# Adaptive scale and shift computed as rows and turned into columns in the setup block; second half of the first pair's normalised transpose moved into the attention block's opening step

A Trainium2 kernel in raw Bass, reviewed for correctness before it was run.

## The reference

~~~python
import numpy as np
import jax
import jax.numpy as jnp
def _softmax(x, axis=-1):
    return jax.nn.softmax(x, axis=axis)
def _gelu(x):
    return jax.nn.gelu(x, approximate=True)
def _silu(x):
    return jax.nn.silu(x)
def _sigmoid(x):
    return jax.nn.sigmoid(x)
def _layernorm(x, axis=-1, eps=1e-05):
    m = jnp.mean(x, axis=axis, keepdims=True)
    v = jnp.var(x, axis=axis, keepdims=True)
    return (x - m) / jnp.sqrt(v + eps)
def _scatter_add(tgt, idx, src, axis=0):
    return tgt.at[idx].add(src)
def _segment_sum(src, seg, n):
    return jax.ops.segment_sum(src, seg, n)
kernel_name = 'mk_cond_seq_d1_seqx_r2_598c37'
def setup_inputs(seed: int=0):
    np.random.seed(seed)
    _w = jnp.asarray
    def _rec_inputs():
        import jax
        import jax.numpy as jnp
        _rk = jax.random.key(seed)
        x = -0.0005207 + 1.001 * jax.random.normal(jax.random.fold_in(_rk, 1), (64, 128, 512), jnp.float32)
        _lenS = 128 - jax.random.randint(jax.random.fold_in(_rk, 7), (64,), 0, max(1, 128 // 4) + 1, jnp.int32)
        _lenS2 = 128 - jax.random.randint(jax.random.fold_in(_rk, 8), (64,), 0, max(1, 128 // 4) + 1, jnp.int32)
        itok_B_34_63 = jax.random.randint(jax.random.fold_in(_rk, 12), (64,), 34, 64, jnp.int32)
        fside_Bx16xSxS_0 = -1.47943e-05 + 1.00017 * jax.random.normal(jax.random.fold_in(_rk, 13), (64, 16, 128, 128), jnp.float32)
        _validS = jnp.arange(128)[None, :] < _lenS[:, None]
        _validS2 = jnp.arange(128)[None, :] < _lenS2[:, None]
        _causal = jnp.tril(jnp.ones((128, 128), dtype=bool))
        mask_Bx1xSxS_bk0 = jnp.logical_not(jnp.broadcast_to(_validS[:, None, None, :], (64, 1, 128, 128)))
        return (x, itok_B_34_63, fside_Bx16xSxS_0, mask_Bx1xSxS_bk0)
    x, itok_B_34_63, fside_Bx16xSxS_0, mask_Bx1xSxS_bk0 = _rec_inputs()
    def _L0_cond_setup():
        import jax, jax.numpy as jnp
        import numpy as np
        import math
        D_MODEL = 512
        N_HEAD = 16
        HEAD_DIM = D_MODEL // N_HEAD
        D_FF = 2048
        NUM_STEPS = 100.0
        RESCALE = 4000.0
        EPS = 1e-05
        def _sin_emb(t):
            half = D_MODEL // 2
            x = t.astype(jnp.float32) / NUM_STEPS * RESCALE
            freqs = jnp.exp(jnp.arange(half, dtype=jnp.float32) * (-math.log(10000.0) / (half - 1)))
            e = x[:, None] * freqs[None, :]
            return jnp.concatenate([jnp.sin(e), jnp.cos(e)], axis=-1)
        def _ln(x):
            m = jnp.mean(x, axis=-1, keepdims=True)
            v = jnp.var(x, axis=-1, keepdims=True)
            return (x - m) / jnp.sqrt(v + EPS)
        def _gelu2(x):
            return x * jax.nn.sigmoid(1.702 * x)
        key = jax.random.key(seed)
        ks = jax.random.split(key, 24)
        B, S, D, F = (4, 256, D_MODEL, D_FF)
        std = 0.02
        inp = {'src': jax.random.normal(ks[0], (B, S, D), dtype=jnp.float32), 'src_mask': jax.random.randint(ks[1], (B, 1, S, S), 0, 2).astype(bool), 'timestep': jax.random.randint(ks[2], (B,), 0, 100, dtype=jnp.int32), 'attention_bias': jax.random.normal(ks[3], (B, N_HEAD, S, S), dtype=jnp.float32), 'W_ada': jax.random.normal(ks[4], (D, 2 * D), dtype=jnp.float32) * std, 'b_ada': jnp.zeros((2 * D,), dtype=jnp.float32), 'Wq': jax.random.normal(ks[5], (D, D), dtype=jnp.float32) * std, 'bq': jnp.zeros((D,), dtype=jnp.float32), 'Wk': jax.random.normal(ks[6], (D, D), dtype=jnp.float32) * std, 'bk': jnp.zeros((D,), dtype=jnp.float32), 'Wv': jax.random.normal(ks[7], (D, D), dtype=jnp.float32) * std, 'bv': jnp.zeros((D,), dtype=jnp.float32), 'Wo': jax.random.normal(ks[8], (D, D), dtype=jnp.float32) * std, 'bo': jnp.zeros((D,), dtype=jnp.float32), 'W1': jax.random.normal(ks[9], (D, F), dtype=jnp.float32) * std, 'b1': jnp.zeros((F,), dtype=jnp.float32), 'W2': jax.random.normal(ks[10], (F, D), dtype=jnp.float32) * std, 'b2': jnp.zeros((D,), dtype=jnp.float32), 'g2': jnp.ones((D,), dtype=jnp.float32), 'beta2': jnp.zeros((D,), dtype=jnp.float32)}
        return inp
    _L0_cond_all = _L0_cond_setup()
    _L0_cond_in = {k: v for k, v in _L0_cond_all.items() if k in ('W_ada', 'b_ada', 'Wq', 'bq', 'Wk', 'bk', 'Wv', 'bv', 'Wo', 'bo', 'W1', 'b1', 'W2', 'b2', 'g2', 'beta2')}
    del _L0_cond_all
    return {'x': x, 'itok_B_34_63': itok_B_34_63, 'fside_Bx16xSxS_0': fside_Bx16xSxS_0, 'mask_Bx1xSxS_bk0': mask_Bx1xSxS_bk0, 'L0_cond_W_ada': _L0_cond_in['W_ada'], 'L0_cond_b_ada': _L0_cond_in['b_ada'], 'L0_cond_Wq': _L0_cond_in['Wq'], 'L0_cond_bq': _L0_cond_in['bq'], 'L0_cond_Wk': _L0_cond_in['Wk'], 'L0_cond_bk': _L0_cond_in['bk'], 'L0_cond_Wv': _L0_cond_in['Wv'], 'L0_cond_bv': _L0_cond_in['bv'], 'L0_cond_Wo': _L0_cond_in['Wo'], 'L0_cond_bo': _L0_cond_in['bo'], 'L0_cond_W1': _L0_cond_in['W1'], 'L0_cond_b1': _L0_cond_in['b1'], 'L0_cond_W2': _L0_cond_in['W2'], 'L0_cond_b2': _L0_cond_in['b2'], 'L0_cond_g2': _L0_cond_in['g2'], 'L0_cond_beta2': _L0_cond_in['beta2']}
def reference(x, itok_B_34_63, fside_Bx16xSxS_0, mask_Bx1xSxS_bk0, L0_cond_W_ada, L0_cond_b_ada, L0_cond_Wq, L0_cond_bq, L0_cond_Wk, L0_cond_bk, L0_cond_Wv, L0_cond_bv, L0_cond_Wo, L0_cond_bo, L0_cond_W1, L0_cond_b1, L0_cond_W2, L0_cond_b2, L0_cond_g2, L0_cond_beta2):
    import jax
    import jax.numpy as jnp
    def _L0_cond_ref(src, src_mask, timestep, attention_bias, W_ada, b_ada, Wq, bq, Wk, bk, Wv, bv, Wo, bo, W1, b1, W2, b2, g2, beta2):
        import jax, jax.numpy as jnp
        import numpy as np
        import math
        D_MODEL = 512
        N_HEAD = 16
        HEAD_DIM = D_MODEL // N_HEAD
        D_FF = 2048
        NUM_STEPS = 100.0
        RESCALE = 4000.0
        EPS = 1e-05
        def _sin_emb(t):
            half = D_MODEL // 2
            x = t.astype(jnp.float32) / NUM_STEPS * RESCALE
            freqs = jnp.exp(jnp.arange(half, dtype=jnp.float32) * (-math.log(10000.0) / (half - 1)))
            e = x[:, None] * freqs[None, :]
            return jnp.concatenate([jnp.sin(e), jnp.cos(e)], axis=-1)
        def _ln(x):
            m = jnp.mean(x, axis=-1, keepdims=True)
            v = jnp.var(x, axis=-1, keepdims=True)
            return (x - m) / jnp.sqrt(v + EPS)
        def _gelu2(x):
            return x * jax.nn.sigmoid(1.702 * x)
        B, S, D = src.shape
        emb = jax.nn.silu(_sin_emb(timestep)) @ W_ada + b_ada
        scale, shift = jnp.split(emb[:, None, :], 2, axis=-1)
        x = _ln(src) * (1.0 + scale) + shift
        q = (x @ Wq + bq).reshape(B, S, N_HEAD, HEAD_DIM).transpose(0, 2, 1, 3)
        k = (x @ Wk + bk).reshape(B, S, N_HEAD, HEAD_DIM).transpose(0, 2, 1, 3)
        v = (x @ Wv + bv).reshape(B, S, N_HEAD, HEAD_DIM).transpose(0, 2, 1, 3)
        scores = jnp.einsum('bhqd,bhkd->bhqk', q / math.sqrt(HEAD_DIM), k)
        scores = scores + attention_bias
        scores = jnp.where(src_mask, -jnp.inf, scores.astype(jnp.float32))
        probs = jax.nn.softmax(scores, axis=-1).astype(v.dtype)
        ctx = jnp.einsum('bhqk,bhkd->bhqd', probs, v)
        ctx = ctx.transpose(0, 2, 1, 3).reshape(B, S, D)
        x = x + (ctx @ Wo + bo)
        h = _ln(x) * g2 + beta2
        ff = _gelu2(h @ W1 + b1) @ W2 + b2
        return x + ff
    x = _L0_cond_ref(x, mask_Bx1xSxS_bk0, itok_B_34_63, fside_Bx16xSxS_0, L0_cond_W_ada, L0_cond_b_ada, L0_cond_Wq, L0_cond_bq, L0_cond_Wk, L0_cond_bk, L0_cond_Wv, L0_cond_bv, L0_cond_Wo, L0_cond_bo, L0_cond_W1, L0_cond_b1, L0_cond_W2, L0_cond_b2, L0_cond_g2, L0_cond_beta2)
    return x
_drawn_inputs = setup_inputs
def setup_inputs(seed=0):
    import zlib
    import numpy as np
    out = dict(_drawn_inputs(seed))
    spreads = {'L0_cond_b_ada': (0.0, 0.1),
     'L0_cond_bq': (0.0, 0.8),
     'L0_cond_bk': (0.0, 0.8),
     'L0_cond_bv': (0.0, 0.1),
     'L0_cond_bo': (0.0, 0.1),
     'L0_cond_b1': (0.0, 0.1),
     'L0_cond_b2': (0.0, 0.1),
     'L0_cond_g2': (1.0, 0.2),
     'L0_cond_beta2': (0.0, 0.36)}
    factors = {'L0_cond_Wq': 8.0, 'L0_cond_Wk': 8.0}
    for name, (base, spread) in spreads.items():
        noise = np.random.default_rng([zlib.crc32(name.encode()), seed]).standard_normal(out[name].shape)
        drawn = base * np.exp(spread * noise) if base else spread * noise
        out[name] = jnp.asarray(drawn.astype(out[name].dtype))
    for name, factor in factors.items():
        out[name] = (out[name] * factor).astype(out[name].dtype)
    return out
~~~

## The kernel before

This version passed the check below.

Parts that the change does not touch are left out, as marked.

~~~python
import math
from collections import namedtuple
from contextlib import ExitStack
import numpy as np
import concourse.bass as bass
from concourse import mybir
F32 = mybir.dt.float32
F32R = mybir.dt.float32r
I32 = mybir.dt.int32
U8 = mybir.dt.uint8
ACT = mybir.ActivationFunctionType
ALU = mybir.AluOpType
P = 128
EPS = 1e-5
NUM_STEPS, RESCALE = 100.0, 4000.0
LOWEST = -3.0e38
ROUND = 1.5 * 2.0**23
TWO_PI = 2.0 * math.pi
PI_A = 6.28125
PI_B = float(np.float32(np.round((TWO_PI - PI_A) * 2**20) / 2**20))
PI_C = TWO_PI - PI_A - PI_B
DMA = 16
def at_least(eng, sem, count):
    if isinstance(count, int) and count <= 0:
        return
    eng.wait_ge(sem, count)
def variance(dve, st, part, mean, ve, stats_ok, done, var_ready, n, rows):
    even, odd, half = st[:, :, 0:3], st[:, :, 3:6], rows // 2
    at_least(dve, *stats_ok)
    dve.tensor_tensor(part[:, 0, :], even[:, :, 1], odd[:, :, 1], ALU.subtract)
    dve.tensor_tensor(part[:, 1, :], even[:, :, 2], odd[:, :, 2], ALU.add)
    dve.tensor_tensor(part[:, 2, :], even[:, :, 1], odd[:, :, 1], ALU.add).then_inc(done, 1)
    at_least(dve, done, n * 3 + 1)
    dve.tensor_tensor(part[:, 3, :], part[:, 0, :], part[:, 0, :], ALU.mult)
    dve.tensor_scalar(mean, part[:, 2, :], 0.5, None, ALU.mult).then_inc(done, 1)
    at_least(dve, done, n * 3 + 2)
    dve.scalar_tensor_tensor(out=part[:, 0, :], in0=part[:, 3, :], scalar=half / 2.0, in1=part[:, 1, :],
                             op0=ALU.mult, op1=ALU.add).then_inc(done, 1)
    at_least(dve, done, n * 3 + 3)
    dve.tensor_scalar(ve, part[:, 0, :], 1.0 / rows, EPS, ALU.mult, ALU.add).then_inc(var_ready, 1)
def split(dve, hi, lo, of, hi_sem, done, n):
    dve.tensor_copy(hi, of).then_inc(hi_sem, 1)
    at_least(dve, hi_sem, n + 1)
    dve.tensor_tensor(lo, of, hi.bitcast(F32), ALU.subtract).then_inc(done, 1)
class FirstNorm:
    def __init__(self, nc, ctx, x, ident, psX):
        sb = lambda name, shape, dt=F32: ctx.enter_context(nc.sbuf_tensor(name, shape, dt))
        sem = lambda name: ctx.enter_context(nc.semaphore(name))
        B, _, DM = x.shape
# ... lines 50 to 61 left out
    def load(self, sp, q):
        at_least(sp, self.xn_ready, q * 2)
        sp.dma_start(self.xin[:, :, :], self.rows[:, bass.ds(q * 2, 2), :]).then_inc(self.x_in, DMA)
    def statistics(self, dve, q):
        at_least(dve, self.x_in, (q + 1) * DMA)
# ... lines 67 to 81 left out
    def transpose(self, pe, q, b):
        at_least(pe, self.xn_ready, q * 2 + (b + 1))
        at_least(pe, self.xt_copied, q * 2 + b)
        for c in range(self.CH):
            last = pe.transpose(self.psX[:, c, :], self.xn[:, b, c * P:(c + 1) * P], self.ident[:, :])
        last.then_inc(self.xt_done, 1)
    def copy(self, act, q, b):
        at_least(act, self.xt_done, q * 2 + (b + 1))
        at_least(act, self.x_split, q * 2 + b)
        at = bass.ds(q * 2 + b, 1)
        for c in range(self.CH):
            last = act.activation(self.xTf[:, c, :], self.psX[:, c, :], ACT.Identity,
                                  scale=self.adaT[:, c, at], bias=self.adaT[:, self.CH + c, at])
        last.then_inc(self.xt_copied, 1)
    def split(self, dve, q, b):
        at_least(dve, self.xt_copied, q * 2 + (b + 1))
        at_least(dve, self.q_done, q * 4)
        at = slice(b * P, (b + 1) * P)
        split(dve, self.xT[0][:, :, at], self.xT[1][:, :, at], self.xTf[:, :, :], self.x_hi, self.x_split, q * 2 + b)
def setup_block(nc, d, w, norm, ada_rows, bq_s, bk_c, bv_bc, kbd, raw_o, wo_in):
    B, DM = d["x"].shape[0], d["x"].shape[2]
    HALF, CH, HD = DM // 2, DM // P, DM // 16
    assert 2 * B == P
    ident = norm.ident
    with ExitStack() as ctx:
        sb = lambda name, shape, dt=F32: ctx.enter_context(nc.sbuf_tensor(name, shape, dt))
        sem = lambda name: ctx.enter_context(nc.semaphore(name))
        names = "vkq"
        raw = [sb(f"raw_{n}", [P, CH, DM]) for n in names]
        split_w = [w["qkvo".index(n)] for n in names]
        w_ada = sb("w_ada", [P, CH, 2 * DM])
        b_ada = sb("b_ada", [P, 2 * CH])
        bo_bc = sb("bo_bc", [B, DM])
        bq_raw = sb("bq_raw", [P, CH])
        t_int = sb("t_int", [P, 1], I32)
        col = sb("col", [P, 8])
        quarter = sb("quarter", [P, 2])
        q_hi = sb("q_hi", [P, 1], F32R)
        freqs, angle, turns, rest = (sb(n, [P, HALF]) for n in ("freqs", "angle", "turns", "rest"))
        emb, expm, gate = (sb(n, [P, HALF]) for n in ("emb", "expm", "gate"))
        embT = sb("embT", [P, 2, CH // 2, B])
        rows = sb("rows", [B, 2 * DM])
        psT = ctx.enter_context(nc.psum_tensor("psT", [P, CH // 2, 2 * B], F32))
        psA = ctx.enter_context(nc.psum_tensor("psA", [P, 2 * CH, B], F32))
        psR = ctx.enter_context(nc.psum_tensor("psR", [B, 2, DM], F32))
        small_in, ada_in, bias_in, w_in = sem("small_in"), sem("ada_in"), sem("row_bias_in"), [sem(f"w_in{i}") for i in range(3)]
        zeroed, ident_ok, gate_ok, sin_ok, exp_ok = sem("zeroed"), sem("ident_ok"), sem("gate_ok"), sem("sin_ok"), sem("exp_ok")
        quarter_ok, rest_ok, chain, gate_turned, embT_ok, ada_done, ada_ok, rows_turned, rows_ok, rows_out, w_hi = (
            sem("quarter_ok"), sem("rest_ok"), sem("chain"), sem("gate_turned"), sem("embT_ok"), sem("ada_done"),
            sem("ada_ok"), sem("rows_turned"), sem("rows_ok"), sem("rows_out"), sem("w_hi"))
        block = ctx.enter_context(nc.Block())
        @block.sync
        def _(sp):
            for half in (slice(0, B), slice(B, 2 * B)):
                sp.dma_start(t_int[half, :], d["t"].rearrange("(b a) -> b a", a=1)).then_inc(small_in, DMA)
            sp.dma_start(freqs[:, :], d["freqs"].rearrange("(a f) -> a f", a=1).to_broadcast([P, HALF])).then_inc(small_in, DMA)
            norm.load(sp, 0)
            sp.dma_start(w_ada[:, :, :], d["W_ada"].rearrange("(c p) n -> p c n", p=P)).then_inc(ada_in, DMA)
            with nc.allow_non_contiguous_dma(reason="bias columns"):
                for t, name in ((b_ada, "b_ada"), (bq_raw, "bq"), (bk_c, "bk")):
                    sp.dma_start(t[:, :], d[name].rearrange("(c p) -> p c", p=P)).then_inc(bias_in, DMA)
            for i, n in enumerate(names):
                sp.dma_start(raw[i][:, :, :], d["W" + n].rearrange("(c p) n -> p c n", p=P)).then_inc(w_in[i], DMA)
                if i == 0:
                    sp.dma_start(bo_bc[:, :], d["bo"].rearrange("(a f) -> a f", a=1).to_broadcast([B, DM])).then_inc(bias_in, DMA)
                    sp.dma_start(bv_bc[:, :], d["bv"].rearrange("(a f) -> a f", a=1).to_broadcast([P, DM])).then_inc(bias_in, DMA)
            sp.dma_start(raw_o[:, :, :], d["Wo"].rearrange("(c p) n -> p c n", p=P)).then_inc(wo_in, DMA)
            sp.wait_ge(rows_ok, 2)
            sp.dma_start(ada_rows, rows[:, :]).then_inc(rows_out, DMA)
            sp.wait_ge(rows_out, DMA)
        @block.gpsimd
        def _(pool):
            for a in range(2):
                for c, unit in enumerate((1.0, TWO_PI)):
                    pool.memset(quarter[a * B:(a + 1) * B, c:c + 1], 0.25 * unit * a).then_inc(quarter_ok, 1)
            pool.wait_ge(quarter_ok, 4)
            pool.memset(norm.expo[:, :], -0.5).then_inc(quarter_ok, 1)
            pool.memset(ident[:, :], 0.0).then_inc(ident_ok, 1)
            pool.wait_ge(ident_ok, 1)
            pool.affine_select(out=ident[:, :], in_=ident[:, :], compare_op=ALU.not_equal, fill=1.0,
                               base=0, pattern=[[-1, P]], channel_multiplier=1).then_inc(ident_ok, 1)
            pool.wait_ge(quarter_ok, 5)
            norm.root(pool, 0)
            for t in kbd:
                pool.memset(t[:, :, :, :, :].bitcast(F32), 0.0).then_inc(zeroed, 1)
            pool.wait_ge(zeroed, len(kbd))
        @block.scalar
        def _(act):
            def high(i):
                act.wait_ge(w_in[i], DMA)
                act.activation(split_w[i][0][:, :, :], raw[i][:, :, :], ACT.Copy).then_inc(w_hi, 1)
            act.wait_ge(rest_ok, 1)
            act.activation(emb[:, :], rest[:, :], ACT.Sin).then_inc(sin_ok, 1)
            act.wait_ge(sin_ok, 1)
            act.activation(expm[:, :], emb[:, :], ACT.Exp, scale=-1.0).then_inc(exp_ok, 1)
            high(0)
            act.wait_ge(ada_ok, 2)
            norm.copy(act, 0, 0)
            high(1)
            norm.copy(act, 0, 1)
            high(2)
        @block.tensor
        def _(pe):
            pe.wait_ge(ident_ok, 2)
            pe.wait_ge(gate_ok, 1)
            for c in range(CH // 2):
                last = pe.transpose(psT[:, c, :], gate[:, c * P:(c + 1) * P], ident[:, :])
            last.then_inc(gate_turned, 1)
            norm.transpose(pe, 0, 0)
            pe.wait_ge(embT_ok, 1)
            pe.wait_ge(ada_in, DMA)
            for n in range(2 * CH):
                for c in range(CH):
                    last = pe.matmul(psA[:, n, :], w_ada[:, c, n * P:(n + 1) * P], embT[:, c // 2, c % 2, :],
                                     start=(c == 0), stop=(c == CH - 1))
            last.then_inc(ada_done, 1)
            pe.wait_ge(ada_ok, 2)
            for n in range(2 * CH):
                last = pe.transpose(psR[:, n // CH, n % CH * P:(n % CH + 1) * P], norm.adaT[:, n, :], ident[:, :])
            last.then_inc(rows_turned, 1)
            norm.transpose(pe, 0, 1)
        @block.vector
        def _(dve):
            count = [0]
            def then(ins):
                count[0] += 1
                ins.then_inc(chain, 1)
                dve.wait_ge(chain, count[0])
            def low(i):
                dve.wait_ge(w_hi, i + 1)
                dve.tensor_tensor(split_w[i][1][:, :, :], raw[i][:, :, :], split_w[i][0][:, :, :].bitcast(F32), ALU.subtract)
            dve.wait_ge(small_in, 3 * DMA)
            then(dve.tensor_copy(col[:, 0:1], t_int[:, :]))
            then(dve.tensor_scalar(col[:, 1:2], col[:, 0:1], 1.0 / NUM_STEPS, None, ALU.mult))
            then(dve.tensor_copy(q_hi[:, :], col[:, 1:2]))
            then(dve.tensor_tensor(col[:, 2:3], col[:, 1:2], q_hi[:, :].bitcast(F32), ALU.subtract))
            then(dve.scalar_tensor_tensor(out=col[:, 3:4], in0=q_hi[:, :].bitcast(F32), scalar=-NUM_STEPS,
                                          in1=col[:, 0:1], op0=ALU.mult, op1=ALU.add))
            then(dve.scalar_tensor_tensor(out=col[:, 4:5], in0=col[:, 2:3], scalar=-NUM_STEPS,
                                          in1=col[:, 3:4], op0=ALU.mult, op1=ALU.add))
            then(dve.scalar_tensor_tensor(out=col[:, 5:6], in0=col[:, 4:5], scalar=1.0 / NUM_STEPS,
                                          in1=col[:, 1:2], op0=ALU.mult, op1=ALU.add))
            then(dve.tensor_scalar(col[:, 6:7], col[:, 5:6], RESCALE, None, ALU.mult))
            then(dve.tensor_scalar(angle[:, :], freqs[:, :], col[:, 6:7], None, ALU.mult))
            k, r = turns[:, :], rest[:, :]
            dve.wait_ge(quarter_ok, 5)
            then(dve.tensor_scalar(k, angle[:, :], 1.0 / TWO_PI, quarter[:, 0:1], ALU.mult, ALU.add))
            then(dve.tensor_scalar(k, k, ROUND, None, ALU.add))
            then(dve.tensor_scalar(k, k, ROUND, None, ALU.subtract))
            then(dve.scalar_tensor_tensor(out=r, in0=k, scalar=-PI_A, in1=angle[:, :], op0=ALU.mult, op1=ALU.add))
            then(dve.scalar_tensor_tensor(out=r, in0=k, scalar=-PI_B, in1=r, op0=ALU.mult, op1=ALU.add))
            then(dve.scalar_tensor_tensor(out=r, in0=k, scalar=-PI_C, in1=r, op0=ALU.mult, op1=ALU.add))
            then(dve.tensor_scalar(r, r, quarter[:, 1:2], None, ALU.add))
            dve.tensor_scalar(r, r, 3.1415925, -3.1415925, ALU.min, ALU.max).then_inc(rest_ok, 1)
            norm.statistics(dve, 0)
            dve.wait_ge(exp_ok, 1)
            then(dve.tensor_scalar(expm[:, :], expm[:, :], 1.0, None, ALU.add))
            then(dve.reciprocal(expm[:, :], expm[:, :]))
            dve.tensor_tensor(gate[:, :], emb[:, :], expm[:, :], ALU.mult).then_inc(gate_ok, 1)
            for b in range(2):
                norm.normalize(dve, 0, b)
            dve.wait_ge(gate_turned, 1)
            dve.tensor_copy(embT[:, :, :, :], psT[:, :, :].rearrange("p c (a b) -> p a c b", a=2)).then_inc(embT_ok, 1)
            low(0)
            dve.wait_ge(bias_in, 5 * DMA)
            dve.tensor_scalar(bq_s[:, :], bq_raw[:, :], HD ** -0.5, None, ALU.mult)
            dve.wait_ge(ada_done, 1)
            column = lambda half: b_ada[:, half].unsqueeze(2).to_broadcast([P, CH, B])
            scale, shift = slice(0, CH), slice(CH, 2 * CH)
            dve.scalar_tensor_tensor(out=norm.adaT[:, scale, :], in0=psA[:, scale, :], scalar=1.0, in1=column(scale),
                                     op0=ALU.add, op1=ALU.add).then_inc(ada_ok, 1)
            dve.tensor_tensor(norm.adaT[:, shift, :], psA[:, shift, :], column(shift), ALU.add).then_inc(ada_ok, 1)
            dve.wait_ge(rows_turned, 1)
            dve.tensor_copy(rows[:, 0:DM], psR[:, 0, :]).then_inc(rows_ok, 1)
            dve.tensor_tensor(rows[:, DM:], psR[:, 1, :], bo_bc[:, :], ALU.add).then_inc(rows_ok, 1)
            norm.split(dve, 0, 0)
            low(1)
            norm.split(dve, 0, 1)
            low(2)
Stages = namedtuple("Stages", "attn prev proj turn norm start")
def stages(p, pairs):
    there = lambda q: 0 <= q < pairs
    return Stages(there(p), there(p - 1), there(p + 1), p >= 0 and there(p + 1), there(p + 2), p == -1)
def attention_block(nc, d, w, norm, ada_rows, resid, psD, bq_s, bk_c, bv_bc, kbd, raw_o, wo_in):
    B, S, DM = d["x"].shape
    H = d["bias"].shape[1]
    HD, CH = DM // H, DM // P
    HG = P // HD
    G = H // HG
    PAIRS, SLOTS = B // 2, 2 * G
    wq, wk, wv, wo = w
    with ExitStack() as ctx:
        sb = lambda name, shape, dt=F32: ctx.enter_context(nc.sbuf_tensor(name, shape, dt))
        sem = lambda name: ctx.enter_context(nc.semaphore(name))
# ... lines 276 to 290 left out
        psS = [ctx.enter_context(nc.psum_tensor(f"psS{i}", [P, HG, S], F32)) for i in range(2)]
        psP = [ctx.enter_context(nc.psum_tensor(f"psP{i}", [P, HG, P], F32)) for i in range(2)]
        psC = ctx.enter_context(nc.psum_tensor("psC", [P, G, P], F32))
        adab_in = sem("adab_in")
        bias_in = [sem(f"bias_in{b}") for b in range(2)]
        kbd_in = [sem(f"kbd_in{b}") for b in range(2)]
        r_out = [sem(f"r_out{b}") for b in range(2)]
# ... lines 298 to 300 left out
        q_copied, q_hi, q_split = sem("q_copied"), sem("q_hi"), sem("q_split")
        q_done, res_ready, xT, ident = norm.q_done, norm.res_ready, norm.xT, norm.ident
        mask_in = [sem(f"mask_in{b}") for b in range(2)]
        neg_ready = [sem(f"neg_ready{b}") for b in range(2)]
# ... lines 305 to 308 left out
        ctx_hi, ctx_split, o_done, r_ready = sem("ctx_hi"), sem("ctx_split"), sem("o_done"), sem("r_ready")
        block = ctx.enter_context(nc.Block())
        bias_rows = d["bias"].rearrange("b h q k -> q b h k")
        mask_rows = d["mask"].rearrange("b a q k -> q b (a k)")
# ... lines 313 to 323 left out
        def _(sp):
            def load_bias(q, b):
                at_least(sp, score_ready, (q - 1) * SLOTS + (G * b + G))
                for half in (slice(0, H // 2), slice(H // 2, H)):
                    sp.dma_start(bias[:, b, half, :], bias_rows[:, bass.ds(q * 2 + b, 1), half, :]).then_inc(bias_in[b], DMA)
                sp.dma_start(mask[:, b, :], mask_rows[:, bass.ds(q * 2 + b, 1), :]).then_inc(mask_in[b], DMA)
            def spread_k(q, b):
                at_least(sp, k_split, q * G + G)
                at_least(sp, qk_done, (q - 1) * SLOTS + (G * b + G))
                for j in range(HG):
                    rows = slice(HD * j, HD * j + HD)
                    sp.dma_start(kbd[b][rows, :, :, j, :].bitcast(F32), kT[rows, :, :, b * P:(b + 1) * P].bitcast(F32)).then_inc(kbd_in[b], DMA)
            def store(q, b):
                at_least(sp, r_ready, q * 2 + (b + 1))
                sp.dma_start(r_rows[:, bass.ds(q * 2 + b, 1), :], rout[:, b, :]).then_inc(r_out[b], DMA)
            def step(p, u, on):
# ... lines 340 to 344 left out
                if on.proj:
                    at_least(sp, res_ready, p * 2 + 2)
                    sp.dma_start(adab[:, :, :], ada_rows[bass.ds(p * 2 + 2, 2), :].unsqueeze(0)
                                 .to_broadcast([P, 2, 2 * DM])).then_inc(adab_in, DMA)
                if on.prev:
                    store(p - 1, 0)
# ... lines 351 to 359 left out
        def _(pool):
            def add_mask(q, b, g):
# ... lines 362 to 364 left out
                pool.tensor_tensor(bias[:, b, heads, :], bias[:, b, heads, :],
                                   mneg[:, b, :].unsqueeze(1).to_broadcast([P, HG, S]), ALU.add).then_inc(bias_ready[b], 1)
            def normalize_p(t, i):
                at_least(pool, rinv_ready, t + 1)
                pool.tensor_tensor(s[:, i, :, :], s[:, i, :, :], rinv[:, i, :].unsqueeze(2).to_broadcast([P, HG, S]),
                                   ALU.mult).then_inc(prob_ready, 1)
            def residual(q, u, b, prev):
# ... lines 372 to 376 left out
                at_least(pool, res_half, q * 2 + (b + 1))
                pool.tensor_tensor(xres[:, u, b, :], xres[:, u, b, :], adab[:, b, DM:], ALU.add).then_inc(res_ready, 1)
            def step(p, u, on):
                for n in range(SLOTS):
                    b, g = n // G, n % G
                    if on.attn and n or on.prev and n == 0:
                        normalize_p(p * SLOTS + n - 1, (g - 1) % 2)
                    if g == 0 and on.attn:
                        add_mask(p, b, G - 1)
                    if g and b == 0 and on.attn:
                        add_mask(p, 1, g - 1)
                    if g and b == 1 and on.proj:
                        add_mask(p + 1, 0, g - 1)
                    if n in (3, 5) and on.proj:
                        residual(p + 1, 1 - u, n // 4, on.prev)
                    if n == 6 and on.norm:
# ... lines 393 to 395 left out
        def _(act):
            def copy_k(q, g):
                at_least(act, k_done, q * G + (g + 1))
                at_least(act, k_split, q * G + (g - 1))
                act.activation(kf[:, g % 2, :], psD[g % 2][:, 0:2 * P], ACT.Identity,
                               bias=bk_c[:, g:g + 1]).then_inc(k_copied, 1)
            def copy_q(q, g):
                at_least(act, q_done, q * G + (g + 1))
                at_least(act, q_split, q * G + (g - 1))
                act.activation(qf[:, g % 2, :], psD[(g + 1) % 2 if g < 2 else 1][:, 0:2 * P], ACT.Identity,
                               bias=bq_s[:, g:g + 1], scale=HD ** -0.5).then_inc(q_copied, 1)
            def copy_pT(t, i):
                at_least(act, pt_done, t + 1)
                at_least(act, pv_done, t - 1)
                act.activation(pT[:, i, :, :], psP[i][:, :, :], ACT.Copy).then_inc(pt_copied, 1)
            def exps(t, g):
                at_least(act, nmax_ready, t + 1)
                for j in range(HG):
                    last = act.activation(s[:, g % 2, j, :], s[:, g % 2, j, :], ACT.Exp,
                                          bias=nmx[:, g % 2, j:j + 1], accum_out=sums[:, g % 2, j:j + 1])
                last.then_inc(exp_done, 1)
            def step(p, u, on):
                for n in range(SLOTS):
                    b, g = n // G, n % G
                    t = p * SLOTS + n
                    if n < 2 and on.prev or n >= 2 and on.attn:
                        copy_pT(t - 2, g % 2)
                    if on.turn and n < 2:
                        norm.copy(act, p + 1, n)
                    if on.start and n == 4:
                        act.wait_ge(wo_in, DMA)
                        act.activation(wo[0][:, :, :], raw_o[:, :, :], ACT.Copy).then_inc(wo_hi, 1)
                    if on.proj and n in (2, 3):
                        copy_k(p + 1, 2 * n - 4)
                    if on.proj and n in (5, 6):
                        copy_q(p + 1, 2 * n - 10)
                    if on.attn:
                        exps(t, g)
                    if on.proj and n in (2, 3):
                        copy_k(p + 1, 2 * n - 3)
                    if on.proj and n in (5, 7):
                        copy_q(p + 1, n - 4)
            run(act, step)
        @block.vector
        def _(dve):
            def split_k(q, g):
                at_least(dve, k_copied, q * G + (g + 1))
                at_least(dve, kbd_in[1], q * (HG * DMA))
                split(dve, kT[:, 0, g, :], kT[:, 1, g, :], kf[:, g % 2, :], k_hi, k_split, q * G + g)
            def split_q(q, g):
                at_least(dve, q_copied, q * G + (g + 1))
                at_least(dve, qk_done, (q - 1) * SLOTS + (G + g + 1))
                split(dve, qT[0][:, g, :], qT[1][:, g, :], qf[:, g % 2, :], q_hi, q_split, q * G + g)
            def add_bv(q, u, b):
                at_least(dve, v_done, q * 2 + (b + 1))
                at_least(dve, pv_done, (q - 2) * SLOTS + (G * b + G))
                dve.tensor_tensor(v[:, u, b, :], psD[1 - b][:, :], bv_bc[:, :], ALU.add).then_inc(v_ready, 1)
            def scores(p, t, b, g):
                at_least(dve, qk_done, t + 1)
                at_least(dve, bias_ready[b], p * G + (g + 1))
                at_least(dve, pt_done, t - 1)
                dve.tensor_tensor(s[:, g % 2, :, :], psS[g % 2][:, :, :], bias[:, b, HG * g:HG * g + HG, :],
                                  ALU.add).then_inc(score_ready, 1)
                at_least(dve, score_ready, t + 1)
                dve.tensor_reduce(mx[:, g % 2, :], s[:, g % 2, :, :], mybir.AxisListType.X, ALU.max).then_inc(max_done, 1)
# ... lines 461 to 470 left out
            def context(q, b):
                at_least(dve, pv_done, q * SLOTS + (G * b + G))
                at_least(dve, o_done, q * 2 + b)
                split(dve, cT[0][:, :, :], cT[1][:, :, :], psC[:, :, :], ctx_hi, ctx_split, q * 2 + b)
            def add_residual(q, u, b):
                at_least(dve, o_done, q * 2 + (b + 1))
                at_least(dve, res_ready, q * 2 + (b + 1))
                at_least(dve, r_out[b], q * DMA)
                dve.tensor_tensor(rout[:, b, :], psD[0][:, :], xres[:, u, b, :], ALU.add).then_inc(r_ready, 1)
            def step(p, u, on):
                for n in range(SLOTS):
                    b, g = n // G, n % G
                    t = p * SLOTS + n
                    if on.attn and n or on.prev and n == 0:
                        invert(t - 1, (g - 1) % 2)
                    if n == 0 and on.attn:
                        split_q(p, 3)
                    if n == 1 and on.prev:
                        add_residual(p - 1, 1 - u, 0)
                    if n == 2 and on.proj:
                        add_bv(p + 1, 1 - u, 0)
                    if n == 5 and on.prev:
                        add_residual(p - 1, 1 - u, 1)
                    if on.attn:
                        scores(p, t, b, g)
                    if n == 0 and on.attn:
                        negate_mask(p, 1)
                    if n == 4 and on.proj:
                        negate_mask(p + 1, 0)
                    if n < 2 and on.turn:
                        norm.split(dve, p + 1, n)
                    if n == 4 and on.start:
                        dve.wait_ge(wo_hi, 1)
                        dve.tensor_tensor(wo[1][:, :, :], raw_o[:, :, :], wo[0][:, :, :].bitcast(F32),
                                          ALU.subtract).then_inc(wo_split, 1)
                    if n == 2 and on.prev:
                        context(p - 1, 1)
                    if n == 6 and on.attn:
                        context(p, 0)
                    if on.proj:
                        for gg in {3: (0, 1), 4: (2, 3)}.get(n, ()):
                            split_k(p + 1, gg)
                        for gg in {5: (0,), 6: (1,), 7: (2,)}.get(n, ()):
                            split_q(p + 1, gg)
                    if n == 5 and on.norm:
                        norm.statistics(dve, p + 2)
                    if n == 7 and on.norm:
                        norm.normalize(dve, p + 2, 0)
                    if n == 7 and on.proj:
                        add_bv(p + 1, 1 - u, 1)
                    if n == 7 and on.norm:
# ... lines 522 to 524 left out
        def _(pe):
# ... lines 526 to 530 left out
            def qk(p, t, b, g):
# ... lines 532 to 534 left out
                if b == 0:
                    at_least(pe, q_split, p * G + (g + 1))
                at = slice(b * P, (b + 1) * P)
                three(psS[g % 2][:, :, :], [x[:, g, at] for x in qT], [kbd[b][:, i, g, :, :] for i in range(2)],
                      True, True).then_inc(qk_done, 1)
            def transpose_p(t, i):
                at_least(pe, prob_ready, t + 1)
                at_least(pe, pt_copied, t - 1)
                for j in range(HG):
                    last = pe.transpose(psP[i][:, j, :], s[:, i, j, :], ident[:, :])
                last.then_inc(pt_done, 1)
            def pv(q, t, u, b, g):
# ... lines 547 to 550 left out
                for j in range(HG):
                    h = HG * g + j
                    last = pe.matmul(psC[HD * j:HD * j + HD, g, :], v[:, u, b, h * HD:(h + 1) * HD],
                                     pT[:, g % 2, j, :], start=True, stop=True, tile_position=(0, HD * j))
                last.then_inc(pv_done, 1)
            def project_v(q, b, chunks):
                if chunks[0] == 0:
                    at_least(pe, norm.x_split, q * 2 + (b + 1))
                at = slice(b * P, (b + 1) * P)
                for c in chunks:
                    last = three(psD[1 - b][:, :], [x[:, c, at] for x in xT], [m[:, c, :] for m in wv],
# ... lines 562 to 572 left out
                at_least(pe, ctx_split, q * 2 + (b + 1))
                for c in range(CH):
                    last = three(psD[0][:, :], [x[:, c, :] for x in cT], [m[:, c, :] for m in wo], c == 0, c == CH - 1)
                last.then_inc(o_done, 1)
            def dense(p, n, on):
                q = p + 1
                if n == 0:
                    if on.turn:
                        norm.transpose(pe, q, 0)
                    if on.prev:
                        if on.attn:
                            at_least(pe, v_ready, p * 2 + 2)
                        else:
                            at_least(pe, r_ready, p * 2 - 2)
                        project_o(p - 1, 0)
                    if on.turn:
                        norm.transpose(pe, q, 1)
                if n == 1 and on.proj:
                    at_least(pe, q_copied, p * G + G)
                    project_v(q, 0, range(CH))
                if n == 2 and on.proj:
                    if on.prev:
                        at_least(pe, r_ready, p * 2 - 1)
                    else:
                        at_least(pe, v_ready, p * 2 + 2)
                    project_t(q, 0, wk, 0, k_done)
                    at_least(pe, v_ready, q * 2 + 1)
                    project_t(q, 1, wk, 1, k_done)
                if n == 3 and on.proj:
                    at_least(pe, k_copied, q * G + 1)
                    project_t(q, 2, wk, 0, k_done)
                    at_least(pe, k_copied, q * G + 2)
                    project_t(q, 3, wk, 1, k_done)
                if n == 4 and on.prev:
                    if on.proj:
                        at_least(pe, k_copied, q * G + 3)
                    else:
                        at_least(pe, r_ready, p * 2 - 1)
                    project_o(p - 1, 1)
                if n == 5 and on.proj:
                    at_least(pe, k_copied, q * G + 4)
                    project_t(q, 0, wq, 1, q_done)
# ... lines 615 to 618 left out
                    project_t(q, 1, wq, 0, q_done)
                if n == 6 and on.proj:
                    at_least(pe, q_copied, q * G + 1)
                    project_t(q, 2, wq, 1, q_done)
                    at_least(pe, q_copied, q * G + 2)
                    project_v(q, 1, range(CH // 2))
                if n == 7 and on.proj:
                    project_v(q, 1, range(CH // 2, CH))
                    at_least(pe, q_copied, q * G + 3)
# ... lines 628 to 630 left out
            def step(p, u, on):
                for n in range(SLOTS):
# ... lines 633 to 636 left out
                    dense(p, n, on)
                    if on.attn and n or on.prev and n == 0:
                        transpose_p(t - 1, (g - 1) % 2)
                    if n == 1 and on.prev:
# ... lines 641 to 646 left out
def feed_block(nc, d, resid, ident, out):
    B, S, DM = d["x"].shape
    FF = d["W1"].shape[1]
    CH, J = DM // P, FF // P
    NB = 4
    GROUPS, ROWS = B // NB, NB * P
    with ExitStack() as ctx:
        sb = lambda name, shape, dt=F32: ctx.enter_context(nc.sbuf_tensor(name, shape, dt))
        sem = lambda name: ctx.enter_context(nc.semaphore(name))
# ... lines 656 to 667 left out
        psH = [ctx.enter_context(nc.psum_tensor(f"psH{i}", [P, ROWS], F32)) for i in range(2)]
        psY = [ctx.enter_context(nc.psum_tensor(f"psY{i}", [P, DM], F32)) for i in range(NB)]
        psX = [ctx.enter_context(nc.psum_tensor(f"psX2{i}", [P, CH, P], F32)) for i in range(2)]
# ... lines 671 to 683 left out
        NORM_AT = (6, 8, 10, 12)
# ... lines 685 to 693 left out
        def _(sp):
# ... lines 695 to 710 left out
            with nc.allow_non_contiguous_dma(reason="columns of biases and gains"):
                sp.dma_start(g2_c[:, :], d["g2"].rearrange("(c p) -> p c", p=P)).then_inc(cols_in, DMA)
                sp.dma_start(be_c[:, :], d["beta2"].rearrange("(c p) -> p c", p=P)).then_inc(cols_in, DMA)
                sp.dma_start(b1_c[:, :], d["b1"].rearrange("(c p) -> p c", p=P)).then_inc(cols_in, DMA)
            sp.dma_start(b2_bc[:, :], d["b2"].rearrange("(a f) -> a f", a=1).to_broadcast([P, DM])).then_inc(rows_in, DMA)
            run(sp, group)
            for i in range(2):
                sp.wait_ge(y_out[i], GROUPS // 2 * NB * DMA)
        @block.gpsimd
        def _(pool):
            def prepare(n, u):
                at_least(pool, var_ready, n + 1)
                pool.tensor_tensor(rstd[:, :], ve[:, :], expo[:, :], ALU.pow).then_inc(rstd_ready, 1)
                for b in range(NB):
                    at_least(pool, hn_ready, n * NB + (b + 1))
                    pool.tensor_tensor(r[:, u, b, :], r[:, u, b, :], b2_bc[:, :], ALU.add).then_inc(b2_added, 1)
            def group(n, u, first, more):
                if more:
# ... lines 729 to 735 left out
        def _(act):
# ... lines 737 to 749 left out
            def split_raw(j):
                act.wait_ge(w_in[j % 2], 2 * DMA * (j // 2 + 1))
                act.activation(w1[0][:, :, j * P:(j + 1) * P], raw1[:, j % 2, :, :], ACT.Copy).then_inc(w_hi, 1)
                act.activation(w2[0][:, j, :], raw2[:, j % 2, :], ACT.Copy).then_inc(w_hi, 1)
            def group(n, u, first, more):
                for j in range(J):
# ... lines 756 to 767 left out
        def _(dve):
# ... lines 769 to 797 left out
            def split_raw(j):
                dve.wait_ge(w_hi, 2 * j + 2)
                dve.tensor_tensor(w1[1][:, :, j * P:(j + 1) * P], raw1[:, j % 2, :, :],
                                  w1[0][:, :, j * P:(j + 1) * P].bitcast(F32), ALU.subtract)
                dve.tensor_tensor(w2[1][:, j, :], raw2[:, j % 2, :], w2[0][:, j, :].bitcast(F32),
                                  ALU.subtract).then_inc(w_ready, 1)
            def finish(n, u):
                at_least(dve, down_done, n * J + J)
                at_least(dve, b2_added, n * NB + NB)
                for b in range(NB):
                    dve.tensor_tensor(r[:, u, b, :], psY[b][:, :], r[:, u, b, :], ALU.add).then_inc(y_ready, 1)
            def group(n, u, first, more):
                for j in range(J):
# ... lines 811 to 873 left out
def layer(nc, d, out):
    B, S, DM = d["x"].shape
    CH, H = DM // P, d["bias"].shape[1]
    assert S == P and DM == 4 * P and H == 16 and B % 4 == 0
    resid = nc.dram_tensor("resid", [B, S, DM], F32, kind="Internal").ap()
    ada_rows = nc.dram_tensor("ada_rows", [B, 2 * DM], F32, kind="Internal").ap()
    with ExitStack() as whole:
        ident = whole.enter_context(nc.sbuf_tensor("ident", [P, P], F32))
        with ExitStack() as ctx:
            sb = lambda name, shape, dt=F32: ctx.enter_context(nc.sbuf_tensor(name, shape, dt))
# ... lines 884 to 886 left out
            raw_o, wo_in = sb("raw_o", [P, CH, DM]), ctx.enter_context(nc.semaphore("wo_in"))
            psX = ctx.enter_context(nc.psum_tensor("psX", [P, CH, P], F32))
            psD = [ctx.enter_context(nc.psum_tensor(f"psD{i}", [P, DM], F32)) for i in range(2)]
# ... lines 890 to 893 left out
_INS = {"x": "x", "t": "itok_B_34_63", "bias": "fside_Bx16xSxS_0", "mask": "mask_Bx1xSxS_bk0"} | {
    n: f"L0_cond_{n}" for n in ("W_ada", "b_ada", "Wq", "bq", "Wk", "bk", "Wv", "bv", "Wo", "bo",
                                "W1", "b1", "W2", "b2", "g2", "beta2")}
def kernel(**inputs):
# ... lines 898 to 906 left out
    for name, a in arrays.items():
        d[name[3:]] = nc.dram_tensor(name, a.shape, mybir.dt.from_np(a.dtype), kind="ExternalInput").ap()
    out = nc.dram_tensor("out", arrays["in_x"].shape, F32, kind="ExternalOutput").ap()
# ... lines 910 to 913 left out
~~~

## The change

The conditioning product now takes the embedding as the stationary operand and `W_ada` as the moving one, so eight 512-wide matmuls replace thirty-two 64-wide ones and give the rows directly. Eight transposes then turn those rows into the columns that `norm.copy` needs. The weight splits are issued together before the conditioning result is awaited. Batch 1 of the first pair is transposed, copied and split in attention step `p == -1` instead of in setup.

~~~diff
--- before.py
+++ after.py
@@ -109,9 +109,9 @@
         names = "vkq"
         raw = [sb(f"raw_{n}", [P, CH, DM]) for n in names]
         split_w = [w["qkvo".index(n)] for n in names]
         w_ada = sb("w_ada", [P, CH, 2 * DM])
-        b_ada = sb("b_ada", [P, 2 * CH])
+        b_ada = sb("b_ada", [B, 2 * DM])
         bo_bc = sb("bo_bc", [B, DM])
         bq_raw = sb("bq_raw", [P, CH])
         t_int = sb("t_int", [P, 1], I32)
         col = sb("col", [P, 8])
@@ -119,17 +119,18 @@
         q_hi = sb("q_hi", [P, 1], F32R)
         freqs, angle, turns, rest = (sb(n, [P, HALF]) for n in ("freqs", "angle", "turns", "rest"))
         emb, expm, gate = (sb(n, [P, HALF]) for n in ("emb", "expm", "gate"))
         embT = sb("embT", [P, 2, CH // 2, B])
+        ada = sb("ada", [B, 2 * DM])
         rows = sb("rows", [B, 2 * DM])
         psT = ctx.enter_context(nc.psum_tensor("psT", [P, CH // 2, 2 * B], F32))
-        psA = ctx.enter_context(nc.psum_tensor("psA", [P, 2 * CH, B], F32))
-        psR = ctx.enter_context(nc.psum_tensor("psR", [B, 2, DM], F32))
+        psA = ctx.enter_context(nc.psum_tensor("psA", [B, 2, DM], F32))
+        psC = ctx.enter_context(nc.psum_tensor("psC_ada", [P, 2 * CH, B], F32))
         small_in, ada_in, bias_in, w_in = sem("small_in"), sem("ada_in"), sem("row_bias_in"), [sem(f"w_in{i}") for i in range(3)]
         zeroed, ident_ok, gate_ok, sin_ok, exp_ok = sem("zeroed"), sem("ident_ok"), sem("gate_ok"), sem("sin_ok"), sem("exp_ok")
-        quarter_ok, rest_ok, chain, gate_turned, embT_ok, ada_done, ada_ok, rows_turned, rows_ok, rows_out, w_hi = (
+        quarter_ok, rest_ok, chain, gate_turned, embT_ok, ada_done, ada_ok, ada_turned, adaT_ok, rows_ok, rows_out, w_hi = (
             sem("quarter_ok"), sem("rest_ok"), sem("chain"), sem("gate_turned"), sem("embT_ok"), sem("ada_done"),
-            sem("ada_ok"), sem("rows_turned"), sem("rows_ok"), sem("rows_out"), sem("w_hi"))
+            sem("ada_ok"), sem("ada_turned"), sem("adaT_ok"), sem("rows_ok"), sem("rows_out"), sem("w_hi"))
         block = ctx.enter_context(nc.Block())
         @block.sync
         def _(sp):
             for half in (slice(0, B), slice(B, 2 * B)):
@@ -137,13 +138,14 @@
             sp.dma_start(freqs[:, :], d["freqs"].rearrange("(a f) -> a f", a=1).to_broadcast([P, HALF])).then_inc(small_in, DMA)
             norm.load(sp, 0)
             sp.dma_start(w_ada[:, :, :], d["W_ada"].rearrange("(c p) n -> p c n", p=P)).then_inc(ada_in, DMA)
             with nc.allow_non_contiguous_dma(reason="bias columns"):
-                for t, name in ((b_ada, "b_ada"), (bq_raw, "bq"), (bk_c, "bk")):
+                for t, name in ((bq_raw, "bq"), (bk_c, "bk")):
                     sp.dma_start(t[:, :], d[name].rearrange("(c p) -> p c", p=P)).then_inc(bias_in, DMA)
             for i, n in enumerate(names):
                 sp.dma_start(raw[i][:, :, :], d["W" + n].rearrange("(c p) n -> p c n", p=P)).then_inc(w_in[i], DMA)
                 if i == 0:
+                    sp.dma_start(b_ada[:, :], d["b_ada"].rearrange("(a f) -> a f", a=1).to_broadcast([B, 2 * DM])).then_inc(bias_in, DMA)
                     sp.dma_start(bo_bc[:, :], d["bo"].rearrange("(a f) -> a f", a=1).to_broadcast([B, DM])).then_inc(bias_in, DMA)
                     sp.dma_start(bv_bc[:, :], d["bv"].rearrange("(a f) -> a f", a=1).to_broadcast([P, DM])).then_inc(bias_in, DMA)
             sp.dma_start(raw_o[:, :, :], d["Wo"].rearrange("(c p) n -> p c n", p=P)).then_inc(wo_in, DMA)
             sp.wait_ge(rows_ok, 2)
@@ -173,14 +175,12 @@
             act.wait_ge(rest_ok, 1)
             act.activation(emb[:, :], rest[:, :], ACT.Sin).then_inc(sin_ok, 1)
             act.wait_ge(sin_ok, 1)
             act.activation(expm[:, :], emb[:, :], ACT.Exp, scale=-1.0).then_inc(exp_ok, 1)
-            high(0)
-            act.wait_ge(ada_ok, 2)
+            for i in range(3):
+                high(i)
+            act.wait_ge(adaT_ok, 1)
             norm.copy(act, 0, 0)
-            high(1)
-            norm.copy(act, 0, 1)
-            high(2)
         @block.tensor
         def _(pe):
             pe.wait_ge(ident_ok, 2)
             pe.wait_ge(gate_ok, 1)
@@ -189,18 +189,18 @@
             last.then_inc(gate_turned, 1)
             norm.transpose(pe, 0, 0)
             pe.wait_ge(embT_ok, 1)
             pe.wait_ge(ada_in, DMA)
-            for n in range(2 * CH):
+            for h in range(2):
                 for c in range(CH):
-                    last = pe.matmul(psA[:, n, :], w_ada[:, c, n * P:(n + 1) * P], embT[:, c // 2, c % 2, :],
+                    last = pe.matmul(psA[:, h, :], embT[:, c // 2, c % 2, :], w_ada[:, c, h * DM:(h + 1) * DM],
                                      start=(c == 0), stop=(c == CH - 1))
-            last.then_inc(ada_done, 1)
-            pe.wait_ge(ada_ok, 2)
-            for n in range(2 * CH):
-                last = pe.transpose(psR[:, n // CH, n % CH * P:(n % CH + 1) * P], norm.adaT[:, n, :], ident[:, :])
-            last.then_inc(rows_turned, 1)
-            norm.transpose(pe, 0, 1)
+                last.then_inc(ada_done, 1)
+            for c in range(2 * CH):
+                if c % CH == 0:
+                    pe.wait_ge(ada_ok, c // CH + 1)
+                last = pe.transpose(psC[:, c, :], ada[:, c * P:(c + 1) * P], ident[0:B, 0:B])
+            last.then_inc(ada_turned, 1)
         @block.vector
         def _(dve):
             count = [0]
             def then(ins):
@@ -241,24 +241,23 @@
             for b in range(2):
                 norm.normalize(dve, 0, b)
             dve.wait_ge(gate_turned, 1)
             dve.tensor_copy(embT[:, :, :, :], psT[:, :, :].rearrange("p c (a b) -> p a c b", a=2)).then_inc(embT_ok, 1)
-            low(0)
             dve.wait_ge(bias_in, 5 * DMA)
             dve.tensor_scalar(bq_s[:, :], bq_raw[:, :], HD ** -0.5, None, ALU.mult)
+            for i in range(3):
+                low(i)
             dve.wait_ge(ada_done, 1)
-            column = lambda half: b_ada[:, half].unsqueeze(2).to_broadcast([P, CH, B])
-            scale, shift = slice(0, CH), slice(CH, 2 * CH)
-            dve.scalar_tensor_tensor(out=norm.adaT[:, scale, :], in0=psA[:, scale, :], scalar=1.0, in1=column(scale),
+            dve.scalar_tensor_tensor(out=ada[:, 0:DM], in0=psA[:, 0, :], scalar=1.0, in1=b_ada[:, 0:DM],
                                      op0=ALU.add, op1=ALU.add).then_inc(ada_ok, 1)
-            dve.tensor_tensor(norm.adaT[:, shift, :], psA[:, shift, :], column(shift), ALU.add).then_inc(ada_ok, 1)
-            dve.wait_ge(rows_turned, 1)
-            dve.tensor_copy(rows[:, 0:DM], psR[:, 0, :]).then_inc(rows_ok, 1)
-            dve.tensor_tensor(rows[:, DM:], psR[:, 1, :], bo_bc[:, :], ALU.add).then_inc(rows_ok, 1)
+            dve.wait_ge(ada_done, 2)
+            dve.tensor_tensor(ada[:, DM:], psA[:, 1, :], b_ada[:, DM:], ALU.add).then_inc(ada_ok, 1)
+            dve.wait_ge(ada_turned, 1)
+            dve.tensor_copy(norm.adaT[:, :, :], psC[:, :, :]).then_inc(adaT_ok, 1)
+            dve.wait_ge(ada_ok, 2)
+            dve.tensor_copy(rows[:, 0:DM], ada[:, 0:DM]).then_inc(rows_ok, 1)
+            dve.tensor_tensor(rows[:, DM:], ada[:, DM:], bo_bc[:, :], ALU.add).then_inc(rows_ok, 1)
             norm.split(dve, 0, 0)
-            low(1)
-            norm.split(dve, 0, 1)
-            low(2)
 Stages = namedtuple("Stages", "attn prev proj turn norm start")
 def stages(p, pairs):
     there = lambda q: 0 <= q < pairs
     return Stages(there(p), there(p - 1), there(p + 1), p >= 0 and there(p + 1), there(p + 2), p == -1)
@@ -419,9 +418,9 @@
                     b, g = n // G, n % G
                     t = p * SLOTS + n
                     if n < 2 and on.prev or n >= 2 and on.attn:
                         copy_pT(t - 2, g % 2)
-                    if on.turn and n < 2:
+                    if on.turn and n < 2 or on.start and n == 1:
                         norm.copy(act, p + 1, n)
                     if on.start and n == 4:
                         act.wait_ge(wo_in, DMA)
                         act.activation(wo[0][:, :, :], raw_o[:, :, :], ACT.Copy).then_inc(wo_hi, 1)
@@ -496,9 +495,9 @@
                     if n == 0 and on.attn:
                         negate_mask(p, 1)
                     if n == 4 and on.proj:
                         negate_mask(p + 1, 0)
-                    if n < 2 and on.turn:
+                    if n < 2 and on.turn or n == 1 and on.start:
                         norm.split(dve, p + 1, n)
                     if n == 4 and on.start:
                         dve.wait_ge(wo_hi, 1)
                         dve.tensor_tensor(wo[1][:, :, :], raw_o[:, :, :], wo[0][:, :, :].bitcast(F32),
@@ -584,9 +583,9 @@
                             at_least(pe, v_ready, p * 2 + 2)
                         else:
                             at_least(pe, r_ready, p * 2 - 2)
                         project_o(p - 1, 0)
-                    if on.turn:
+                    if on.proj:
                         norm.transpose(pe, q, 1)
                 if n == 1 and on.proj:
                     at_least(pe, q_copied, p * G + G)
                     project_v(q, 0, range(CH))
~~~

## The check

The check is the build for the chip, then a run in the instruction-level simulator with its race detector on. The run must end, and the outputs must be finite and agree with the reference within bounds. The ways it can end:

A. it passes
B. a data race: two accesses to the same memory (SBUF, PSUM or DRAM) that nothing orders, a PSUM bank conflict among them
C. a semaphore race: a wait that different increments can meet, or an increment or clear that is not ordered with a wait and can change what the wait sees
D. deadlock or hang: instructions wait on each other for ever, whether the build finds the cycle, the simulator stops, or the run times out
E. NaN or inf turns up in an output or on the way
F. wrong values: finite, but they differ from the reference by more than the check allows
G. a read of memory that was never written or still holds another tile's data, or an access out of bounds
H. the build refuses the kernel: no space, an operand or instruction that the hardware rules do not allow, or a check of the builder such as low-precision accumulation
I. the chip stops the program with an error

## The review, before the run

**Conditioning matmul.** `pe.matmul(psA[:, h, :], embT[:, c // 2, c % 2, :], w_ada[:, c, h * DM:(h + 1) * DM], ...)` has K=128, M=64, N=512. The output is [64, 512] and fills one bank. The chunk order is unchanged: sine or cosine half `c // 2`, block `c % 2`, against row chunk `c` of `W_ada`.

**PSUM placement.** `psX` and `psD` hold three banks. `psT` is a 1 KiB tensor, `psA` is two banks and `psC_ada` is one, so at most seven banks are used. The PSUM page of the Trainium skill says one matmul output must lie inside one bank. `psA[:, h, :]` therefore needs `psT` to be padded to a bank. The old 64- and 128-column outputs never tested this. It is the least trusted place, because the allocator is not shown.

**`psA` hand-over.** `ada_done` rises once per `h`. The vector engine waits for 1, reads half 0, waits for 2 and reads half 1. Given bank alignment, the read of half 0 and the write of half 1 touch different banks.

**`ada`.** The vector engine writes two disjoint column halves and increments `ada_ok` for each. The tensor engine waits for `c // CH + 1`, which is 1 at c=0 and 2 at c=4, so every transpose reads finished columns. The vector engine waits for `ada_ok` 2 before it copies to `rows`.

**Transposes.** `ada[:, c * P:(c + 1) * P]` is [64, 128], the identity is `ident[0:B, 0:B]`, and the output is [128, 64] in fp32. Eight of them fill `psC` exactly and nothing accumulates. `ada_turned` gates the copy to `norm.adaT`, and `adaT_ok` gates the scalar engine.

**Values.** The scale half gets 1 plus bias, and the shift half gets bias. `rows` adds `bo` to the shift half only, as before.

**DMA counts.** `bias_in` receives bq, bk, b_ada, bo and bv. That is five DMAs against `5 * DMA`. `b_ada` is now [64, 1024], broadcast like `bo_bc`.

**Setup liveness.** The scalar engine's three `high` calls wait only on weight DMAs, so the vector engine's three `low` calls cannot form a cycle with `adaT_ok`. The twelve semaphore names match twelve values. No use of `psR` or `rows_turned` remains.

**SBUF.** The setup locals come to about 62 KiB per partition. The visible uses in the attention block imply about 77 KiB of locals over the same outer tensors, so setup is not the peak.

**Moved half, p = -1, q = 0.**
- Tensor engine, n=0: `on.proj` is true and `on.turn` false, so only `norm.transpose(pe, 0, 1)` runs. It needs `xn_ready` 2 and `xt_copied` 1, both reached in setup.
- Scalar engine, n=1: the copy needs `xt_done` 2 and `x_split` 1, so `psX` is full and `xTf` is free.
- Vector engine, n=1: the split needs `xt_copied` 2, and `x_hi` reaches 2.
- For p ≥ 0, `on.proj` equals `on.turn`, so the transpose is not duplicated or dropped.

**Readers of `xT`.** `project_v(0, 0)` waits for `x_split` 1 and reads columns 0 to 127, while the split writes 128 to 255. `project_t` at n=2 reads both halves, and its body is left out. In later steps the split of batch 1 also sits at n=1 of the same step. The waits visible before its first call (`r_ready`, `v_ready`) do not cover that split, so the version that passed must order it in lines left out, likely by a wait on `x_split` of `q * 2 + 2` there. With q=0 that would be 2, which would protect the new path too.

**Overwrite of `xn`.** `norm.normalize(dve, 1, ...)` at n=7 follows the vector engine's wait for `xt_copied` 2, so both transposes have finished reading.

**Deadlock at p = -1.** The chain is transpose, copy, split, `project_t`, `copy_k`. Each link comes earlier in its own engine's program than anything depending on it.

**Numerics.** The products are the same fp32 ones with operand roles swapped, and fp32 transposes move values only.

Chances: A 86%, B 4%, C 1%, D 2%, E 1%, F 1%, G 1%, H 4%, I 0%.

Forecast: A.

## The result

The version passed the check.

## Why

The pass agrees with the orderings below.

**Conditioning product.** `embT` is now the stationary operand, so each `psA[:, h, :]` is 64 rows of 512 fp32, exactly one bank of bytes. The matmuls on `embT` follow `pe.wait_ge(embT_ok, 1)`, and `ada_in` covers `w_ada`. `last.then_inc(ada_done, 1)` sits inside the `h` loop, so it rises to 1 and then 2, as the vector engine's two waits expect. Left outside the loop, as in the old code, it would stop at 1 and `dve.wait_ge(ada_done, 2)` would never return (not run).

**Rows to columns.** The vector engine fills `ada` in two halves. The tensor engine waits for `c // CH + 1`: 1 before columns 0 to 511, 2 before 512 to 1023. The input has 64 partitions, which `ident[0:B, 0:B]` matches. `ada_turned` orders the transposes before the vector engine's copy into `norm.adaT`, and `adaT_ok` orders that copy before the scalar engine's read.

**Order of the weight splits.** The scalar engine now issues all three `high(i)` before `act.wait_ge(adaT_ok, 1)`. The vector engine issues all three `low(i)` before it makes `adaT`. The vector engine's move depends on the scalar engine's. Suppose `high(1)` had stayed after the `adaT_ok` wait. In code order, the scalar engine's `adaT_ok` wait would precede `high(1)`, and the vector engine's `low(1)` would precede the `adaT` copy. The scalar engine would then wait for `adaT_ok`, the vector engine would wait for `w_hi` 2, and neither could move (not run).

**Bias count.** `b_ada` left the column loop and joined the row broadcasts, so `bias_in` still gets five DMAs. The vector engine waits for the full `5 * DMA`, so the order in which they land does not matter.

**The moved half.** At p = -1, `on.proj` and `on.start` are true and `on.turn` is false. The three new conditions send exactly one transpose, one copy and one split for q=0, b=1:
- the transpose waits for `xn_ready` 2 and `xt_copied` 1;
- the copy waits for `xt_done` 2 and `x_split` 1;
- the split waits for `xt_copied` 2.

Setup supplies `xn_ready` 2, `xt_copied` 1 and `x_split` 1; each remaining value comes from the link before. For p ≥ 0, `on.proj` equals `on.turn` and `on.start` is false, so later trips are unchanged. With the old `if on.turn:` kept on the tensor engine, `xt_done` would stay at 1 and the copy would wait for 2 for ever (not run).

**Not settled.** Any wait that holds the first K projection until batch 1 of `xT` is split lies in lines left out. The visible `v_ready` and `r_ready` waits do not cover it before `project_t(q, 0, wk, 0, k_done)`. A clean race check supports the review's inference that such a wait exists, but does not show the line. The PSUM allocator is also not shown. A pass is what alignment of `psA` to a bank would give, and the printed code does not prove it. No run with a part of the change removed is shown, so the slips above rest on the code alone.

## On a chip

A run on a chip is not shown. The Trainium skill's PSUM page says that two engines on one bank and quadrant at the same time raise an error, so the vector engine's read of `psA[:, 0, :]` while half 1 may still be written depends on the halves lying in different banks. That rests on the allocator, whose code is not shown.

## The review in hindsight

The forecast was right. The deciding step was treating p = -1 as its own case: the review evaluated `on.turn` and `on.proj` there and matched `xn_ready`, `xt_done`, `xt_copied` and `x_split` link by link. It then noted that "For p ≥ 0, `on.proj` equals `on.turn`", which rules out a second or a missing transpose in later trips.

The `xT` argument was also sound. It found that the visible waits do not order the split of batch 1 before `project_t`, which holds for the first `project_t` at n=2. It then reasoned from the earlier passing version, where the same split already stood at n=1, to a wait in the lines left out.

One point stayed conditional. "Given bank alignment" was never closed by a line, and the review said so, naming it the least trusted place. The old `psR` had the same shape, [B, 2, DM], but with 128-column outputs, so it gave no evidence on 512-column ones. The liveness paragraph could have gone further: it noted that `high` waits only on weight DMAs, but did not say that moving all three `high` calls ahead of the `adaT_ok` wait is what makes the vector engine's new order safe.

## What to carry to other kernels

When work moves from a setup block into a pipeline's first trip, evaluate every stage flag for that trip on each engine and check that the producer, copier and consumer conditions all select the same trips, once each. When two engines' instruction lists are reordered in one change, check the two new orders against each other, since one made without the other can close a waiting cycle. When matmul operands swap roles, recheck the output width against one PSUM bank, the partition count against the identity, and where the increments sit relative to the loops.
